# Zero-filling the per-tree sorted-token DRAM buffers during the attention pipeline, ahead of the token scatters

A Trainium2 kernel in raw Bass, reviewed for correctness before it was run.

## The reference

~~~python
import numpy as np
import jax
import jax.numpy as jnp
def _softmax(x, axis=-1):
    return jax.nn.softmax(x, axis=axis)
def _gelu(x):
    return jax.nn.gelu(x, approximate=True)
def _silu(x):
    return jax.nn.silu(x)
def _sigmoid(x):
    return jax.nn.sigmoid(x)
def _layernorm(x, axis=-1, eps=1e-05):
    m = jnp.mean(x, axis=axis, keepdims=True)
    v = jnp.var(x, axis=axis, keepdims=True)
    return (x - m) / jnp.sqrt(v + eps)
def _scatter_add(tgt, idx, src, axis=0):
    return tgt.at[idx].add(src)
def _segment_sum(src, seg, n):
    return jax.ops.segment_sum(src, seg, n)
kernel_name = 'mk_xattn_ffn_d1_seqx_r4_08d96b'
def setup_inputs(seed: int=0):
    np.random.seed(seed)
    _w = jnp.asarray
    def _rec_inputs():
        import jax
        import jax.numpy as jnp
        _rk = jax.random.key(seed)
        x = 7.22e-05 + 1 * jax.random.normal(jax.random.fold_in(_rk, 1), (16, 256, 256), jnp.float32)
        _lenS = 256 - jax.random.randint(jax.random.fold_in(_rk, 7), (16,), 0, max(1, 256 // 4) + 1, jnp.int32)
        _lenS2 = 256 - jax.random.randint(jax.random.fold_in(_rk, 8), (16,), 0, max(1, 256 // 4) + 1, jnp.int32)
        _ctx_1024P = jax.random.normal(jax.random.fold_in(_rk, 11), (16, 16, 256), jnp.float32)
        _ctx_1024c = jax.random.dirichlet(jax.random.fold_in(_rk, 511), 0.3 * jnp.ones((16,), jnp.float32), (16, 256))
        _ctx_1024t = jnp.einsum('bsk,bkd->bsd', _ctx_1024c, _ctx_1024P)
        _ctx_1024t = _ctx_1024t * jax.lax.rsqrt(jnp.mean(jnp.square(_ctx_1024t)) + 1e-12) * 0.953939
        ctx_1024 = 4.13588e-05 + 0.999923 * (_ctx_1024t + 0.3 * jax.random.normal(jax.random.fold_in(_rk, 611), (16, 256, 256), jnp.float32))
        return (x, ctx_1024)
    x, ctx_1024 = _rec_inputs()
    def _L0_xattn_setup():
        import jax, jax.numpy as jnp
        import numpy as np
        N_HEADS = 16
        D_MODEL = 256
        D_K = D_MODEL // N_HEADS
        key = jax.random.key(seed)
        ks = jax.random.split(key, 7)
        b, n = (4, 512)
        s = 0.02
        return {'Q': jax.random.normal(ks[0], (b, n, D_MODEL), jnp.float32), 'K': jax.random.normal(ks[1], (b, n, D_MODEL), jnp.float32), 'V': jax.random.normal(ks[2], (b, n, D_MODEL), jnp.float32), 'w_q': jax.random.normal(ks[3], (D_MODEL, D_MODEL), jnp.float32) * s, 'w_k': jax.random.normal(ks[4], (D_MODEL, D_MODEL), jnp.float32) * s, 'w_v': jax.random.normal(ks[5], (D_MODEL, D_MODEL), jnp.float32) * s, 'w_o': jax.random.normal(ks[6], (D_MODEL, D_MODEL), jnp.float32) * s}
    _L0_xattn_all = _L0_xattn_setup()
    _L0_xattn_in = {k: v for k, v in _L0_xattn_all.items() if k in ('w_q', 'w_k', 'w_v', 'w_o')}
    del _L0_xattn_all
    def _L0_ffn_setup():
        import jax, jax.numpy as jnp
        import numpy as np
        LATENT = 256
        LEAF_W = 64
        DEPTH = 4
        N_LEAVES = 2 ** DEPTH
        N_NODES = 2 ** DEPTH - 1
        B, S = (4, 512)
        def _fff_params(key, prefix):
            ks = jax.random.split(key, 4)
            d, h, l, n = (LATENT, LEAF_W, N_LEAVES, N_NODES)
            s_in = 1.0 / np.sqrt(d).astype(np.float32)
            s_h = 1.0 / np.sqrt(h).astype(np.float32)
            return {f'{prefix}_node_w': jax.random.normal(ks[0], (n, d), jnp.float32) * s_in, f'{prefix}_node_b': jax.random.normal(ks[1], (n,), jnp.float32) * s_in, f'{prefix}_w1': jax.random.normal(ks[2], (l, d, h), jnp.float32) * s_in, f'{prefix}_b1': jnp.zeros((l, h), jnp.float32), f'{prefix}_w2': jax.random.normal(ks[3], (l, h, d), jnp.float32) * s_h, f'{prefix}_b2': jnp.zeros((l, d), jnp.float32)}
        def _fff(x, node_w, node_b, w1, b1, w2, b2):
            Bx, Sx, D = x.shape
            xf = x.reshape(-1, D)
            N = xf.shape[0]
            cur = jnp.zeros((N,), jnp.int32)
            for _ in range(DEPTH):
                pw = node_w[cur]
                score = jnp.einsum('nd,nd->n', xf, pw) + node_b[cur]
                cur = 2 * cur + 1 + (score >= 0).astype(jnp.int32)
            leaf = cur - N_NODES
            sel = jax.nn.one_hot(leaf, N_LEAVES, dtype=xf.dtype)
            hidden_all = jax.nn.relu(jnp.einsum('nd,ldh->lnh', xf, w1) + b1[:, None, :])
            hidden = hidden_all * sel.T[:, :, None]
            out = jnp.einsum('lnh,lho->no', hidden, w2) + sel @ b2
            return out.reshape(Bx, Sx, D)
        key = jax.random.key(seed)
        kx, kq, kk, kv = jax.random.split(key, 4)
        inp = {'x': jax.random.normal(kx, (B, S, LATENT), jnp.float32)}
        inp.update(_fff_params(kq, 'q'))
        inp.update(_fff_params(kk, 'k'))
        inp.update(_fff_params(kv, 'v'))
        return inp
    _L0_ffn_all = _L0_ffn_setup()
    _L0_ffn_in = {k: v for k, v in _L0_ffn_all.items() if k in ('q_node_w', 'q_node_b', 'q_w1', 'q_b1', 'q_w2', 'q_b2', 'k_node_w', 'k_node_b', 'k_w1', 'k_b1', 'k_w2', 'k_b2', 'v_node_w', 'v_node_b', 'v_w1', 'v_b1', 'v_w2', 'v_b2')}
    del _L0_ffn_all
    return {'x': x, 'ctx_1024': ctx_1024, 'L0_xattn_w_q': _L0_xattn_in['w_q'], 'L0_xattn_w_k': _L0_xattn_in['w_k'], 'L0_xattn_w_v': _L0_xattn_in['w_v'], 'L0_xattn_w_o': _L0_xattn_in['w_o'], 'L0_ffn_q_node_w': _L0_ffn_in['q_node_w'], 'L0_ffn_q_node_b': _L0_ffn_in['q_node_b'], 'L0_ffn_q_w1': _L0_ffn_in['q_w1'], 'L0_ffn_q_b1': _L0_ffn_in['q_b1'], 'L0_ffn_q_w2': _L0_ffn_in['q_w2'], 'L0_ffn_q_b2': _L0_ffn_in['q_b2'], 'L0_ffn_k_node_w': _L0_ffn_in['k_node_w'], 'L0_ffn_k_node_b': _L0_ffn_in['k_node_b'], 'L0_ffn_k_w1': _L0_ffn_in['k_w1'], 'L0_ffn_k_b1': _L0_ffn_in['k_b1'], 'L0_ffn_k_w2': _L0_ffn_in['k_w2'], 'L0_ffn_k_b2': _L0_ffn_in['k_b2'], 'L0_ffn_v_node_w': _L0_ffn_in['v_node_w'], 'L0_ffn_v_node_b': _L0_ffn_in['v_node_b'], 'L0_ffn_v_w1': _L0_ffn_in['v_w1'], 'L0_ffn_v_b1': _L0_ffn_in['v_b1'], 'L0_ffn_v_w2': _L0_ffn_in['v_w2'], 'L0_ffn_v_b2': _L0_ffn_in['v_b2']}
def reference(x, ctx_1024, L0_xattn_w_q, L0_xattn_w_k, L0_xattn_w_v, L0_xattn_w_o, L0_ffn_q_node_w, L0_ffn_q_node_b, L0_ffn_q_w1, L0_ffn_q_b1, L0_ffn_q_w2, L0_ffn_q_b2, L0_ffn_k_node_w, L0_ffn_k_node_b, L0_ffn_k_w1, L0_ffn_k_b1, L0_ffn_k_w2, L0_ffn_k_b2, L0_ffn_v_node_w, L0_ffn_v_node_b, L0_ffn_v_w1, L0_ffn_v_b1, L0_ffn_v_w2, L0_ffn_v_b2):
    import jax
    import jax.numpy as jnp
    def _L0_xattn_ref(Q, K, V, w_q, w_k, w_v, w_o):
        import jax, jax.numpy as jnp
        import numpy as np
        N_HEADS = 16
        D_MODEL = 256
        D_K = D_MODEL // N_HEADS
        b, n, _ = Q.shape
        q = (Q @ w_q.T).reshape(b, n, N_HEADS, D_K).transpose(0, 2, 1, 3)
        k = (K @ w_k.T).reshape(b, n, N_HEADS, D_K).transpose(0, 2, 1, 3)
        v = (V @ w_v.T).reshape(b, n, N_HEADS, D_K).transpose(0, 2, 1, 3)
        scores = jnp.einsum('bhqd,bhkd->bhqk', q, k) / jnp.sqrt(jnp.float32(D_K))
        causal = jnp.tril(jnp.ones((n, n), dtype=bool))
        scores = jnp.where(causal[None, None], scores, -jnp.inf)
        weights = jax.nn.softmax(scores, axis=-1)
        attn = jnp.einsum('bhqk,bhkd->bhqd', weights, v)
        attn = attn.transpose(0, 2, 1, 3).reshape(b, n, D_MODEL)
        return attn @ w_o.T
    def _L0_ffn_ref(x, q_node_w, q_node_b, q_w1, q_b1, q_w2, q_b2, k_node_w, k_node_b, k_w1, k_b1, k_w2, k_b2, v_node_w, v_node_b, v_w1, v_b1, v_w2, v_b2):
        import jax, jax.numpy as jnp
        import numpy as np
        LATENT = 256
        LEAF_W = 64
        DEPTH = 4
        N_LEAVES = 2 ** DEPTH
        N_NODES = 2 ** DEPTH - 1
        B, S = (4, 512)
        def _fff_params(key, prefix):
            ks = jax.random.split(key, 4)
            d, h, l, n = (LATENT, LEAF_W, N_LEAVES, N_NODES)
            s_in = 1.0 / np.sqrt(d).astype(np.float32)
            s_h = 1.0 / np.sqrt(h).astype(np.float32)
            return {f'{prefix}_node_w': jax.random.normal(ks[0], (n, d), jnp.float32) * s_in, f'{prefix}_node_b': jax.random.normal(ks[1], (n,), jnp.float32) * s_in, f'{prefix}_w1': jax.random.normal(ks[2], (l, d, h), jnp.float32) * s_in, f'{prefix}_b1': jnp.zeros((l, h), jnp.float32), f'{prefix}_w2': jax.random.normal(ks[3], (l, h, d), jnp.float32) * s_h, f'{prefix}_b2': jnp.zeros((l, d), jnp.float32)}
        def _fff(x, node_w, node_b, w1, b1, w2, b2):
            Bx, Sx, D = x.shape
            xf = x.reshape(-1, D)
            N = xf.shape[0]
            cur = jnp.zeros((N,), jnp.int32)
            for _ in range(DEPTH):
                pw = node_w[cur]
                score = jnp.einsum('nd,nd->n', xf, pw) + node_b[cur]
                cur = 2 * cur + 1 + (score >= 0).astype(jnp.int32)
            leaf = cur - N_NODES
            sel = jax.nn.one_hot(leaf, N_LEAVES, dtype=xf.dtype)
            hidden_all = jax.nn.relu(jnp.einsum('nd,ldh->lnh', xf, w1) + b1[:, None, :])
            hidden = hidden_all * sel.T[:, :, None]
            out = jnp.einsum('lnh,lho->no', hidden, w2) + sel @ b2
            return out.reshape(Bx, Sx, D)
        q = _fff(x, q_node_w, q_node_b, q_w1, q_b1, q_w2, q_b2)
        k = _fff(x, k_node_w, k_node_b, k_w1, k_b1, k_w2, k_b2)
        v = _fff(x, v_node_w, v_node_b, v_w1, v_b1, v_w2, v_b2)
        scale = 1.0 / np.sqrt(LATENT).astype(np.float32)
        attn = jax.nn.softmax(jnp.einsum('bqd,bkd->bqk', q, k) * scale, axis=-1)
        return jnp.einsum('bqk,bkd->bqd', attn, v)
    x = x + _L0_xattn_ref(_layernorm(x, axis=-1), ctx_1024, ctx_1024, L0_xattn_w_q, L0_xattn_w_k, L0_xattn_w_v, L0_xattn_w_o)
    x = x + _L0_ffn_ref(_layernorm(x, axis=-1), L0_ffn_q_node_w, L0_ffn_q_node_b, L0_ffn_q_w1, L0_ffn_q_b1, L0_ffn_q_w2, L0_ffn_q_b2, L0_ffn_k_node_w, L0_ffn_k_node_b, L0_ffn_k_w1, L0_ffn_k_b1, L0_ffn_k_w2, L0_ffn_k_b2, L0_ffn_v_node_w, L0_ffn_v_node_b, L0_ffn_v_w1, L0_ffn_v_b1, L0_ffn_v_w2, L0_ffn_v_b2)
    return x
_drawn_inputs = setup_inputs
def setup_inputs(seed=0):
    import zlib
    import numpy as np
    out = dict(_drawn_inputs(seed))
    spreads = {'L0_ffn_q_b1': (0.0, 0.8),
     'L0_ffn_q_b2': (0.0, 0.8),
     'L0_ffn_k_b1': (0.0, 0.8),
     'L0_ffn_k_b2': (0.0, 0.8),
     'L0_ffn_v_b1': (0.0, 0.594),
     'L0_ffn_v_b2': (0.0, 0.315)}
    factors = {'L0_xattn_w_q': 8.0,
     'L0_xattn_w_k': 8.0,
     'L0_ffn_q_node_b': 7.64,
     'L0_ffn_q_w1': 2.822,
     'L0_ffn_k_node_b': 8.0,
     'L0_ffn_k_w1': 2.752,
     'L0_ffn_v_node_b': 2.772}
    for name, (base, spread) in spreads.items():
        noise = np.random.default_rng([zlib.crc32(name.encode()), seed]).standard_normal(out[name].shape)
        drawn = base * np.exp(spread * noise) if base else spread * noise
        out[name] = jnp.asarray(drawn.astype(out[name].dtype))
    for name, factor in factors.items():
        out[name] = (out[name] * factor).astype(out[name].dtype)
    return out
~~~

## The kernel before

This version produced NaN or inf:

~~~text
NonfiniteError: xs_dram0 has 8960 nan elements, 13.671875%
~~~

Parts that the change does not touch are left out, as marked.

~~~python
from contextlib import ExitStack
import concourse.bass as bass
import numpy as np
from concourse import mybir
FP, BF, FR, I32 = mybir.dt.float32, mybir.dt.bfloat16, mybir.dt.float32r, mybir.dt.int32
ALU, ACT, AX = mybir.AluOpType, mybir.ActivationFunctionType, mybir.AxisListType
P = 128
NB, S, D = 16, 256, 256
T = S // P
C = D // P
NH = 16
DK = D // NH
HQ = 32 // DK
PARTS = 4
KS = PARTS * DK
KM = KS + 2
TREES, LEAVES, NODES, HID = 3, 16, 15, 64
TL = TREES * LEAVES
RUN = P
NTOK = NB * S
BLOCKS = (NTOK - LEAVES) // RUN + LEAVES
BLOCKS += -BLOCKS % 8
ROWS = BLOCKS * RUN
EPS = 1e-5
NEG = -3.0e38
SC = DK ** -0.5
SC2 = D ** -0.5
PAIRS = NH // 2
STACKS = 5
LAG = 3
RING = 3
NAL = 22
PIECES = 4
U = 4
UP = 4
PAIRB = BLOCKS // 2
W2, B1 = C * HID, C * HID + D
WROW = B1 + 1
HORDER = [8 * c + 2 * g + par for c in range(C) for par in range(HQ) for g in range(4)]
def build(nc, x, ctxT, wqT, wkT, wvT, woT, nodeT, nodeb, leafw1, leafw2, out):
    ctx = ExitStack()
    scope = ExitStack()
    with ctx:
        def sb(name, shape, dt=FP, at=ctx):
            return at.enter_context(nc.sbuf_tensor(name, shape, dt))
        def sem(name):
            return ctx.enter_context(nc.semaphore(name))
        def sems(name, n=2):
            return [sem(f"{name}{i}") for i in range(n)]
        xs_dram = [nc.dram_tensor(f"xs_dram{t}", [ROWS, D], FP, kind="Internal").ap() for t in range(TREES)]
        parts_dram = [nc.dram_tensor(f"parts_dram{i}", [2, C, 2, P, S], FP, kind="Internal").ap() for i in range(2)]
        ys_dram = [nc.dram_tensor(f"ys_dram{t}", [ROWS, D], FP, kind="Internal").ap() for t in range(TREES)]
        x1_dram = nc.dram_tensor("x1_dram", [NTOK, D], FP, kind="Internal").ap()
        ident = sb("ident", [P, P])
        identb = sb("identb", [P, P], BF)
        mask2 = sb("mask2", [P, 2 * P], BF)
        trib = sb("trib", [P, P], BF)
        onesb = sb("onesb", [P, P], BF)
        xn2s = [sb(f"xn2s{i}", [P, T, D]) for i in range(RING)]
        wl0 = sb("wl0", [P, LEAVES, WROW])
        place = sb("place", [P, NB * T * TREES], I32)
        cnt = [sb(f"cnt{i}", [P, TL]) for i in range(2)]
        cnt_i = sb("cnt_i", [P, TL], I32)
        pages = [sb(f"pages{i}", [P, TL], I32) for i in range(2)]
        ends = [sb(f"ends{i}", [P, TL]) for i in range(2)]
        shift = [sb(f"shift{i}", [P, TL]) for i in range(2)]
        smask, lidx, npg, npsum, first, moved, delta, dstep, inside0, inside1, owner, owned = (
            sb(n, [P, TL]) for n in ("smask", "lidx", "npg", "npsum", "first", "moved", "delta", "dstep",
                                     "inside0", "inside1", "owner", "owned"))
        pgno_i, lidx_i = sb("pgno_i", [P, 1], I32), sb("lidx_i", [P, TL], I32)
        pgno = sb("pgno", [P, 1])
        rk, over, jump, base, row, own = (sb(n, [P, T, TL]) for n in ("rk", "over", "jump", "base", "row", "own"))
        placef = sb("placef", [P, T * TREES])
        leafcol = sb("leafcol", [P, TREES])
        leafdiag = sb("leafdiag", [P, TREES, BLOCKS], BF)
        blockleaf = sb("blockleaf", [P, TREES * BLOCKS], I32)
        pairs = [ctx.enter_context(nc.psum_tensor(f"banks{i}", [P, 2, 512], FP)) for i in range(4)]
        banks = [pairs[i // 2][:, i % 2, :] for i in range(8)]
        def at(name, shape, dt=FP):
            return sb(name, shape, dt, scope)
        wq, wk, wv, wo = (at(n, [P, C, D]) for n in ("wq", "wk", "wv", "wo"))
        ndT = at("ndT", [P, C, TREES * NODES])
        ndb = at("ndb", [P, T, TREES * NODES])
        xt = [at(f"xt{i}", [P, T, D]) for i in range(2)]
        ct = [at(f"ct{i}", [P, C, S]) for i in range(2)]
        xr = [at(f"xr{i}", [P, T, D]) for i in range(2)]
        xn = [at(f"xn{i}", [P, T, D]) for i in range(2)]
        xnT = at("xnT", [P, C * S])
        q_hi, q_lo, k_hi, k_lo = ([at(f"{n}{i}", [P, C, S], FR) for i in range(2)]
                                  for n in ("q_hi", "q_lo", "k_hi", "k_lo"))
        q4 = [at(f"q4{i}", [KM, NH, S], FR) for i in range(2)]
        k4 = [at(f"k4{i}", [KM, NH, S], FR) for i in range(2)]
        vp = [at(f"vp{i}", [P, T, NH, 32]) for i in range(2)]
        pt = at("pt", [P, NH, 384])
        mneg = [at(f"mneg{i}", [P, T, NH]) for i in range(2)]
        m_hi, m_lo = at("m_hi", [NH, S], FR), at("m_lo", [NH, S], FR)
        nd = [at(f"nd{i}", [P, C * S]) for i in range(HQ)]
        rden = [at(f"rden{i}", [P, T * C * 4]) for i in range(HQ)]
        arow = at("arow", [P, T, D])
        aT = at("aT", [P, C * S])
        x1 = [at(f"x1{i}", [P, T, D]) for i in range(2)]
        xn2T = at("xn2T", [P, C * S])
        st1, st2 = at("st1", [P, T, 6]), at("st2", [P, T, 6])
        mv1, mv2 = at("mv1", [P, T, 2]), at("mv2", [P, T, 2])
        ve1, ve2, rs1, rs2 = (at(n, [P, T]) for n in ("ve1", "ve2", "rs1", "rs2"))
        mhalf = at("mhalf", [P, T])
        sc = at("sc", [P, T, TREES * NODES])
        g2 = at("g2", [P, T * TREES, NODES, 2])
        l2, l3 = at("l2", [P, T * TREES, 4]), at("l3", [P, T * TREES, 8])
        oh = [at(f"oh{i}", [P, T * TREES * LEAVES], BF) for i in range(2)]
        scope.close()
        wb = [sb(f"wb{i}", [P, 2, WROW]) for i in range(UP)]
        xb = [sb(f"xb{i}", [P, 2, D]) for i in range(UP)]
        xbT = [sb(f"xbT{i}", [P, C, 2, P]) for i in range(2)]
        hT = [[sb(f"hT{i}_{e}", [P, P]) for e in range(2)] for i in range(2)]
        yb = [sb(f"yb{i}", [P, 2, D]) for i in range(UP)]
        q_all, k_all = (sb(n, [P, NB, T * D]) for n in ("q_all", "k_all"))
        ffn = ExitStack()
        wl = [wl0] + [sb(f"wl{t}", [P, LEAVES, WROW], FP, ffn) for t in range(1, TREES)]
        ffn.close()
        pidx = [sb(f"pidx{i}", [P, T * TREES], I32) for i in range(U)]
        qr, kr, vr = ([sb(f"{n}{i}", [P, T, D]) for i in range(U)] for n in ("qr", "kr", "vr"))
        qT, kT = ([sb(f"{n}{i}", [P, C * S]) for i in range(2)] for n in ("qT", "kT"))
        pr = [sb(f"pr{i}", [P, T, S]) for i in range(2)]
        prT = [sb(f"prT{i}", [P, T, S]) for i in range(2)]
        m2, mb2, sum2, rsum2 = ([sb(f"{n}{i}", [P, T]) for i in range(2)]
                                for n in ("m2", "mb2", "sum2", "rsum2"))
        x1r = [sb(f"x1r{i}", [P, T, D]) for i in range(U)]
        res = [sb(f"res{i}", [P, T, D]) for i in range(U)]
        consts, weights = sem("consts"), sem("weights")
        wt_late, w_pad = sems("wt_late", TREES), sem("w_pad")
        x_in, c_in, xr_in = sems("x_in"), sems("c_in"), sems("xr_in")
        (stats1, aggr1, var1, rstd1, xn_done, xnT_ps, xnT_sb, q_ps, qh_sb, ql_sb, k_ps, kh_sb, kl_sb,
         v_ps, v_sb, s_ps, max_sb, mT_ps, mh_sb, ml_sb, st_ps, exp_sb, sel_sb, pv_ps, nd_sb, ndT_ps, rden_sb, a_sb, aT_ps, aT_sb,
         wo_ps, x1_sb, stats2, aggr2, var2, rstd2, xn2_sb, xn2T_ps, xn2T_sb, node_ps, sc_sb,
         g_step, lvl2, lvl3, oh_sb, rank_ps, alloc, alloc_const) = (
            sem(n) for n in
            ("stats1 aggr1 var1 rstd1 xn_done xnT_ps xnT_sb q_ps qh_sb ql_sb k_ps kh_sb kl_sb "
             "v_ps v_sb s_ps max_sb mT_ps mh_sb ml_sb st_ps exp_sb sel_sb pv_ps nd_sb ndT_ps rden_sb a_sb aT_ps aT_sb "
             "wo_ps x1_sb stats2 aggr2 var2 rstd2 xn2_sb xn2T_ps xn2T_sb node_ps sc_sb "
             "g_step lvl2 lvl3 oh_sb rank_ps alloc alloc_const").split())
        stacked = [sems(f"stacked_r{r}_") for r in range(4)]
        unloaded = sems("unloaded")
        passed = sem("passed")
        m_row, k_ones = sem("m_row"), sem("k_ones")
        x1_out = sems("x1_out")
        owned_sb, leafcol_sb, leafdiag_sb, leaf_ps, leaves = (
            sem(n) for n in "owned_sb leafcol_sb leafdiag_sb leaf_ps leaves".split())
        scat = [sems(f"scat{t}_", RING) for t in range(TREES)]
        (xbT_ps, xbT_sb, h_ps, h_sb, y_ps, y_sb, w_cp, hT_one, hT_pad) = (
            sem(n) for n in "xbT_ps xbT_sb h_ps h_sb y_ps y_sb w_cp hT_one hT_pad".split())
        xb_in, y_out = sems("xb_in", UP), sems("y_out", UP)
        q_in, k_in = sem("q_in"), sem("k_in")
        qk_in, v_in = sems("qk_in", U), sems("v_in", U)
        (idx_cp, tq_ps, qT_sb, tk_ps, kT_sb, s2_ps, m2_sb, mb2_sb, e2_sb, rs2_sb, pT_ps, pT_sb, o_ps,
         res_sb) = (sem(n) for n in ("idx_cp tq_ps qT_sb tk_ps kT_sb s2_ps m2_sb mb2_sb e2_sb rs2_sb "
                                     "pT_ps pT_sb o_ps res_sb").split())
        x1r_in, r_out = sems("x1r_in", U), sems("r_out", U)
        def ge(eng, semaphore, value):
            if not isinstance(value, int) or value > 0:
                eng.wait_ge(semaphore, value)
        def apart(eng):
            eng.sem_inc(passed)
        def pipeline(step):
            for b in range(-3, NB + 3):
                step(b, b // 2, b % 2)
        def al(m, k):
            return NAL * m + k
        def scattered(eng, tree, m):
            eng.wait_ge(scat[tree][m % RING], 16 * T * (m // RING + 1))
        def has(b, k):
            return 0 <= b + k < NB
        def upto(b, k):
            return min(b + k + 1, NB)
        def ge_edge(eng, semaphore, b, k):
            ge(eng, semaphore, upto(b, k))
        NCONST = 11
        NALC = 11
        S_BANKS, ST_BANKS, W_BANKS, G6, G7 = pairs[0], pairs[1], banks[4:6], banks[6], banks[7]
        block = ctx.enter_context(nc.Block())
        @block.sync
        def _(sp):
            def load_x(b, s):
                ge(sp, xn_done, T * (b - 1))
                sp.dma_start(xt[s][:], x[bass.ds(b * S, S), :].rearrange("(t p) d -> p t d", p=P)).then_inc(x_in[s], 16)
            def load_c(b, s):
                ge(sp, v_ps, b - 1)
                sp.dma_start(ct[s][:], ctxT[bass.ds(b * D, D), :].rearrange("(c p) k -> p c k", p=P)).then_inc(c_in[s], 16)
            def load_xr(b, s):
                ge(sp, x1_sb, b - 1)
                sp.dma_start(xr[s][:], x[bass.ds(b * S, S), :].rearrange("(t p) d -> p t d", p=P)).then_inc(xr_in[s], 16)
            def unload(b, n, s, m):
                hi, lo, hi_sem, lo_sem = ((q_hi, q_lo, qh_sb, ql_sb), (k_hi, k_lo, kh_sb, kl_sb))[m]
                if m == 0:
                    for r in range(4):
                        ge(sp, stacked[r][s], 16 * STACKS * n)
                sp.wait_ge(hi_sem, b + 1)
                sp.wait_ge(lo_sem, b + 1)
                for r, part in enumerate((hi, lo)):
                    sp.dma_start(parts_dram[s][m, :, r].rearrange("c p k -> p c k"), part[s][:].bitcast(FP)).then_inc(unloaded[s], 16)
            def stack(b, s, r, ms=(0, 1)):
                ge(sp, st_ps, PAIRS * (b - 2) + 2 * r + 2)
                c, par = r // HQ, r % HQ
                hs = slice(4 * r, 4 * r + 4)
                def rows(m, r0, r1):
                    return parts_dram[s][m, c, r0:r1].rearrange("r (d h e) k -> (r d) h e k", h=4, e=HQ)[:, :, par, :]
                for m, full, at_row, src in ((0, q4, 0, rows(0, 0, 2)), (0, q4, 2, rows(0, 1, 2)), (0, q4, 3, rows(0, 0, 1)),
                                             (1, k4, 0, rows(1, 0, 2)), (1, k4, 2, rows(1, 0, 2))):
                    if m in ms:
                        sp.dma_start(full[s][DK * at_row:DK * at_row + src.shape[0], hs, :].bitcast(FP), src).then_inc(stacked[r][s], 16)
            def step(b, n, u):
                early = b == -3
                if b == 0:
                    sp.dma_start(wl0[:, :, 0:W2], leafw1[0]).then_inc(wt_late[0], 16)
                    sp.wait_ge(w_pad, 1)
                    sp.dma_start(wl0[0:HID + 1, :, W2:WROW], leafw2[0]).then_inc(wt_late[0], 16)
                if has(b, 3) and not early:
                    load_x(b + 3, 1 - u)
                if has(b, 1):
                    stack(b + 1, 1 - u, 2)
                if has(b, 1):
                    stack(b + 1, 1 - u, 3)
                if has(b, 2):
                    unload(b + 2, n + 1, u, 0)
                if has(b, -1):
                    load_xr(b - 1, 1 - u)
                if has(b, -2):
                    ge(sp, x1_sb, b - 1)
                    sp.dma_start(x1_dram[bass.ds((b - 2) * S, S), :].rearrange("(t p) d -> p t d", p=P),
                                 x1[u][:]).then_inc(x1_out[u], 16)
                if has(b, 2):
                    sp.wait_ge(unloaded[u], 64 * (n + 1) + 32)
                    unload(b + 2, n + 1, u, 1)
                    stack(b + 2, u, 0, ms=(0,))
                    sp.wait_ge(unloaded[u], 64 * (n + 2))
                    stack(b + 2, u, 0, ms=(1,))
                if has(b, 3) and not early:
                    load_c(b + 3, 1 - u)
                if has(b, 2):
                    stack(b + 2, u, 1)
            load_x(0, 0)
            load_c(0, 0)
            sp.wait_ge(consts, NCONST)
            pipeline(step)
            for s in range(2):
                sp.wait_ge(x1_out[s], 16 * (NB // 2))
            def load_table(t, k):
                ls = slice(k * LEAVES // PIECES, (k + 1) * LEAVES // PIECES)
# ... lines 249 to 251 left out
            def pair_rows(ap, g):
                return ap[bass.ds(g * 2 * RUN, 2 * RUN), :].rearrange("(o p) d -> p o d", p=P)
            def load_pair(tree, i, w):
                g = i * UP + w
                ge(sp, xbT_ps, g + 1 - UP)
                sp.dma_start(xb[w][:], pair_rows(xs_dram[tree], g - tree * PAIRB)).then_inc(xb_in[w], 16)
            def store_pair(tree, i, w):
                g = i * UP + w
                sp.wait_ge(y_sb, g + 1)
                sp.dma_start(pair_rows(ys_dram[tree], g - tree * PAIRB), yb[w][:]).then_inc(y_out[w], 16)
            K = PAIRB // UP
# ... lines 263 to 275 left out
            def rows(ap, b):
                return ap[bass.ds(b * S, S), :].rearrange("(t p) d -> p t d", p=P)
            def load_qk(i, u):
                b = i * U + u
# ... lines 280 to 308 left out
        def _(pe):
            mm = nc.tensor.matmul
            def project(ps, w, actT):
                for o in range(C):
                    for c in range(C):
                        last = mm(ps[:, o * S:o * S + S], w[:, c, o * P:o * P + P], actT(c),
                                  start=(c == 0), stop=(c == C - 1))
                return last
            def scores(b, n, u, j):
                if j % 2 == 0:
# ... lines 319 to 324 left out
                for e in range(2):
                    last = mm(S_BANKS[:, e, P:S + P], identb[:], mask2[:], start=False, stop=True)
                last.then_inc(s_ps, 1)
            def scores_T(b, u, p):
# ... lines 329 to 338 left out
            def weigh(b, u, r):
# ... lines 340 to 343 left out
                if r < HQ:
                    ge(pe, *((a_sb, HQ * (b - 1) + 1) if par == 0 else (aT_sb, b)))
                for kt in range(T):
                    for g in range(4):
                        t = 4 * r + g
                        last = mm(W_BANKS[par][32 * g:32 * g + 32, c * S + kt * P:c * S + S],
                                  vp[u][:, kt, HORDER[t], :],
                                  pt[:, t, 0:S] if kt == 0 else pt[:, t, S:S + P],
                                  start=(kt == 0), stop=(kt == 1))
                last.then_inc(pv_ps, 1)
            def rows_of(b, par):
                pe.wait_ge(nd_sb, HQ * (b - 1) + par + 1)
                for t in range(T):
                    for c in range(C):
                        last = nc.tensor.transpose(W_BANKS[par][:, (t * C + c) * P:(t * C + c) * P + P],
                                                   nd[par][:, c * S + t * P:c * S + t * P + P], ident[:])
                last.then_inc(ndT_ps, 1)
            def step(b, n, u):
                for j in range(PAIRS):
# ... lines 363 to 372 left out
                    if j == 0 and has(b, 0):
# ... lines 374 to 376 left out
                        for t in range(T):
                            last = nc.tensor.transpose(G6[0:NH, t * P:t * P + P], mneg[u][:, t, :], ident[:])
                        last.then_inc(mT_ps, 1)
                    if j == 1 and has(b, 2):
# ... lines 381 to 385 left out
                    if j == 2 and has(b, -3):
                        pe.wait_ge(oh_sb, b - 2)
                        ge(pe, ml_sb, upto(b, 0))
                        o = oh[1 - u]
                        mm(G6[:, 128:128 + TL], trib[:], o[:, 0:TL], start=True, stop=True)
                        mm(G6[:, 192:192 + TL], trib[:], o[:, TL:2 * TL], start=True, stop=False)
                        mm(G6[:, 192:192 + TL], onesb[:], o[:, 0:TL], start=False, stop=True)
                        mm(G6[:, 256:256 + TL], onesb[:], o[:, 0:TL], start=True, stop=False)
                        mm(G6[:, 256:256 + TL], onesb[:], o[:, TL:2 * TL], start=False, stop=True
                           ).then_inc(rank_ps, 1)
                    if j == 3 and has(b, 2):
# ... lines 397 to 402 left out
                    if j == 4 and has(b, -2):
# ... lines 404 to 407 left out
                        for t in range(T):
                            for c in range(C):
                                last = nc.tensor.transpose(G6[:, c * S + t * P:c * S + t * P + P],
                                                           xn2s[(b - 2) % RING][:, t, c * P:c * P + P], ident[:])
                        last.then_inc(xn2T_ps, 1)
                    if j == 5 and has(b, 1):
# ... lines 414 to 424 left out
                    if j == 6 and has(b, -1):
                        pe.wait_ge(a_sb, HQ * b)
                        for t in range(T):
                            for c in range(C):
                                last = nc.tensor.transpose(W_BANKS[1][:, c * S + t * P:c * S + t * P + P],
                                                           arow[:, t, c * P:c * P + P], ident[:])
                        last.then_inc(aT_ps, 1)
                    if j == 6 and has(b, -2):
# ... lines 433 to 447 left out
                    if j == 7 and has(b, 3):
# ... lines 449 to 452 left out
                        for t in range(T):
                            for c in range(C):
                                last = nc.tensor.transpose(G6[:, c * S + t * P:c * S + t * P + P],
                                                           xn[1 - u][:, t, c * P:c * P + P], ident[:])
                        last.then_inc(xnT_ps, 1)
            pe.wait_ge(consts, NCONST)
            pe.wait_ge(weights, 16 * 7)
            pipeline(step)
            pe.wait_ge(leafdiag_sb, TREES)
            pe.wait_ge(x1_sb, NB)
            mm(G7[:, 0:TREES * BLOCKS], onesb[:], leafdiag[:].rearrange("p r b -> p (r b)"),
               start=True, stop=True).then_inc(leaf_ps, 1)
            G = TREES * PAIRB
            def block_T(i, u):
# ... lines 467 to 469 left out
                for c in range(C):
                    for e in range(2):
                        at0 = (c * 2 + e) * P
                        last = nc.tensor.transpose(banks[u % 2][:, at0:at0 + P], xb[u][:, e, c * P:c * P + P], ident[:])
                last.then_inc(xbT_ps, 1)
            def block_h(i, u):
# ... lines 476 to 508 left out
            def transposes(i, u):
                b = i * U + u
                pe.wait_ge(qk_in[u], 32 * (i + 1))
                for ps, src, done, free in ((banks[0], qr[u], tq_ps, qT_sb), (banks[1], kr[u], tk_ps, kT_sb)):
                    ge(pe, free, b)
                    for t in range(T):
                        for c in range(C):
                            last = nc.tensor.transpose(ps[:, c * S + t * P:c * S + t * P + P],
                                                       src[:, t, c * P:c * P + P], ident[:])
                    last.then_inc(done, 1)
            def scores(i, u):
                b, w = i * U + u, u % 2
# ... lines 521 to 528 left out
            def probs_T(i, u):
# ... lines 530 to 532 left out
                for qt in range(T):
                    for kt in range(T):
                        last = nc.tensor.transpose(banks[4 + w][:, kt * S + qt * P:kt * S + qt * P + P],
                                                   pr[w][:, qt, kt * P:kt * P + P], ident[:])
                last.then_inc(pT_ps, 1)
            def values(i, u):
# ... lines 539 to 563 left out
        def _(act):
# ... lines 565 to 617 left out
            for t in range(T):
                act.dma_start(ndb[:, t, :], nodeb.to_broadcast([P, TREES * NODES])).then_inc(weights, 16)
            pipeline(step)
            act.wait_ge(hT_one, 4)
# ... lines 622 to 679 left out
        def _(v):
# ... lines 681 to 695 left out
            def divide(b, par):
# ... lines 697 to 701 left out
                nc.vector.tensor_tensor(arow[:].rearrange("p t (m e c) -> p (t m) e c", e=HQ, c=DK)[:, :, par, :],
                                        heads[:, :, 0:DK],
                                        rden[par][:].unsqueeze(2).to_broadcast([P, T * C * 4, DK]),
                                        ALU.mult).then_inc(a_sb, 1)
            def low_part(b, u, hi, lo, hi_sem, lo_sem):
# ... lines 707 to 773 left out
            def tree(b, n, u):
# ... lines 775 to 782 left out
                R = T * TREES
                src = g2[:, :, 0, :]
                for lvl, (dst, done) in enumerate(((l2[:], lvl2), (l3[:], lvl3),
                                                   (oh[u][:].rearrange("p (r l) -> p r l", l=LEAVES), oh_sb))):
                    m = 2 << lvl
                    if done is oh_sb:
                        ge(v, rank_ps, b - 3)
                        if b >= 4:
                            v.wait_ge(alloc, al(b - 4, 18))
                    nc.vector.tensor_tensor(dst.rearrange("p r (m e) -> p r m e", e=2),
                                            src.unsqueeze(3).to_broadcast([P, R, m, 2]),
                                            g2[:, :, m - 1:2 * m - 1, :], ALU.mult).then_inc(done, 1)
                    if done is not oh_sb:
                        v.wait_ge(done, b - 1)
                    src = dst
            def allocate(m, j):
                s = m % 2
                tt, ts, stt = nc.vector.tensor_tensor, nc.vector.tensor_scalar, nc.vector.scalar_tensor_tensor
                def by_half(tile):
                    return tile[:].unsqueeze(1).to_broadcast([P, T, TL])
                if j == 3:
                    if m == 0:
# ... lines 805 to 807 left out
                    tt(rk[:], G6[:, 128:256].rearrange("p (t m) -> p t m", t=T)[:, :, 0:TL], by_half(cnt[s]),
                       ALU.add).then_inc(alloc, 1)
                    stt(cnt_i[:], G6[:, 256:256 + TL], float(RUN - 1), cnt[s][:], ALU.add, ALU.add).then_inc(alloc, 1)
                    tt(cnt[1 - s][:], G6[:, 256:256 + TL], cnt[s][:], ALU.add).then_inc(alloc, 1)
                if j == 4:
                    v.wait_ge(alloc, al(m, 2))
                    ts(pages[1 - s][:], cnt_i[:], RUN.bit_length() - 1, None, ALU.logical_shift_right).then_inc(alloc, 1)
                    stt(over[:], rk[:], 1.0 / RUN, by_half(pages[s]), ALU.mult, ALU.is_ge).then_inc(alloc, 1)
                    v.wait_ge(alloc, al(m, 4))
                    tt(npg[:], pages[1 - s][:], pages[s][:], ALU.subtract).then_inc(alloc, 1)
                    v.wait_ge(alloc, al(m, 6))
                    nc.vector.tensor_tensor_scan(npsum[:], smask[:], npg[:], 0.0, ALU.mult, ALU.add).then_inc(alloc, 1)
                if j == 5:
                    v.wait_ge(alloc, al(m, 7))
                    last = ends[s][:].rearrange("p (r l) -> p r l", l=LEAVES)[:, :, LEAVES - 1:LEAVES]
                    tt(ends[1 - s][:].rearrange("p (r l) -> p r l", l=LEAVES), npsum[:].rearrange("p (r l) -> p r l", l=LEAVES),
                       last.to_broadcast([P, TREES, LEAVES]), ALU.add).then_inc(alloc, 1)
                    v.wait_ge(alloc, al(m, 8))
                    tt(first[:], ends[1 - s][:], npg[:], ALU.subtract).then_inc(alloc, 1)
# ... lines 827 to 830 left out
                if j == 6:
# ... lines 832 to 838 left out
                    v.wait_ge(alloc, al(m, 14))
                    stt(row[:], base[:], float(RUN), rk[:], ALU.mult, ALU.add).then_inc(alloc, 1)
                    ts(inside0[:], first[:], pgno[:, 0:1], None, ALU.is_le).then_inc(alloc, 1)
                    v.wait_ge(alloc, al(m, 16))
# ... lines 843 to 853 left out
                    nc.vector.tensor_copy(place[:, m * T * TREES:(m + 1) * T * TREES], placef[:]).then_inc(alloc, 1)
            v.wait_ge(consts, NCONST)
            v.wait_ge(weights, 16 * 7)
            pipeline(step)
# ... lines 858 to 863 left out
            for r in range(TREES):
                nc.vector.tensor_scalar(leafdiag[:, r, :], ident[:, 0:BLOCKS], leafcol[:, r:r + 1], None,
                                        ALU.mult).then_inc(leafdiag_sb, 1)
            v.wait_ge(leaf_ps, 1)
# ... lines 868 to 884 left out
            K = PAIRB // UP
            for tree in range(TREES):
                v.wait_ge(wt_late[tree], 32 if tree == 0 else 32 * PIECES)
                for u in range(UP):
                    take_weights(tree, tree * K, u)
# ... lines 890 to 916 left out
                ge(v, r_out[u], 16 * i)
                for t in range(T):
                    nc.vector.scalar_tensor_tensor(res[u][:, t, :], banks[6 + w][:, t * D:t * D + D],
                                                   rsum2[w][:, t:t + 1], x1r[u][:, t, :],
                                                   ALU.mult, ALU.add).then_inc(res_sb, 1)
            def finals(i, more):
                for u in range(U):
                    if u + 2 < U or more:
                        copy_kT(i + (u + 2) // U, (u + 2) % U)
                    copy_pT(i, u)
                    if u + 1 < U or more:
                        maxima(i + (u + 1) // U, (u + 1) % U)
                    finish(i, u)
            copy_kT(0, 0)
            maxima(0, 0)
            copy_kT(0, 1)
            finals(0, True)
            with v.Fori(1, NB // U - 1) as i:
                finals(i, True)
            finals(NB // U - 1, False)
        @block.gpsimd
        def _(gp):
            pool = nc.gpsimd
            for tile, value in ((ident, 0.0), (mask2, 0.0), (trib, 1.0), (onesb, 1.0), (mhalf, -0.5),
                                (vp[0], 1.0), (vp[1], 1.0)):
                pool.memset(tile[:], value).then_inc(consts, 1)
            gp.wait_ge(consts, 7)
            pool.affine_select(out=ident[:], in_=ident[:], compare_op=ALU.not_equal, fill=1.0, base=0,
                               pattern=[[-1, P]], channel_multiplier=1).then_inc(consts, 1)
            m2v = mask2[:].rearrange("p (e k) -> p e k", e=2)
            pool.affine_select(out=m2v, in_=m2v, compare_op=ALU.is_ge, fill=NEG, base=0,
                               pattern=[[0, 2], [-1, P]], channel_multiplier=1).then_inc(consts, 1)
            pool.affine_select(out=trib[:], in_=trib[:], compare_op=ALU.is_gt, fill=0.0, base=0,
                               pattern=[[1, P]], channel_multiplier=-1).then_inc(consts, 1)
            gp.wait_ge(consts, 10)
            pool.tensor_copy(identb[:], ident[:]).then_inc(consts, 1)
            gp.wait_ge(consts, NCONST)
            def late_consts():
                for tile, value in ((cnt[0], 0.0), (pages[0], 0), (ends[0], 0.0), (shift[0], 0.0), (owner, 0.0), (smask, 1.0)):
                    pool.memset(tile[:], value).then_inc(alloc_const, 1)
                pool.iota(pgno_i[:], pattern=[[0, 1]], base=0, channel_multiplier=1).then_inc(alloc_const, 1)
                pool.iota(lidx_i[:], pattern=[[0, TREES], [1, LEAVES]], base=0, channel_multiplier=0).then_inc(alloc_const, 1)
                gp.wait_ge(alloc_const, 8)
                pool.memset(smask[:].rearrange("p (r l) -> p r l", l=LEAVES)[:, :, 0:1], 0.0).then_inc(alloc_const, 1)
                pool.tensor_copy(pgno[:], pgno_i[:]).then_inc(alloc_const, 1)
                pool.tensor_copy(lidx[:], lidx_i[:]).then_inc(alloc_const, 1)
                gp.wait_ge(alloc_const, 11)
                pool.memset(wl0[HID:P, :, W2:WROW], 0.0).then_inc(w_pad, 1)
                gp.wait_ge(w_pad, 1)
            def rsqrt(b, aggr, mv, ve, var_sem, rs, rstd_sem, prev_read):
                gp.wait_ge(aggr, T * (b + 1))
                ge(gp, *prev_read)
                apart(gp)
                pool.tensor_scalar(ve[:], mv[:, :, 1], EPS, None, ALU.add).then_inc(var_sem, 1)
                gp.wait_ge(var_sem, b + 1)
                pool.tensor_tensor(rs[:], ve[:], mhalf[:], ALU.pow).then_inc(rstd_sem, 1)
            def select(b, p):
                gp.wait_ge(exp_sb, PAIRS * b + p + 1)
                apart(gp)
                for cols in (slice(0, P), slice(S, S + P)):
                    dg = pt[:, 2 * p:2 * p + 2, cols]
                    last = pool.affine_select(out=dg, in_=dg, compare_op=ALU.is_ge, fill=0.0, base=0,
                                              pattern=[[0, 2], [1, P]], channel_multiplier=-1)
                last.then_inc(sel_sb, 1)
            def scatter(m, tree):
                gp.wait_ge(alloc, al(m, 22))
                for t in range(T):
                    k = (m * T + t) * TREES + tree
                    gp.indirect_dma_start(xs_dram[tree], bass.IndirectOffsetOnAxis(ap=place[:, k:k + 1], axis=0),
                                          xn2s[m % RING][:, t, :], None).then_inc(scat[tree][m % RING], 16)
            def step(b, n, u):
                for j in range(PAIRS):
                    if j == 7 and b == -2:
                        late_consts()
                    if j in (0, 2, 4) and has(b, -4):
                        scatter(b - 4, j // 2)
                    if j == 1 and has(b, -2):
                        rsqrt(b - 2, aggr2, mv2, ve2, var2, rs2, rstd2, (xn2_sb, T * (b - 2)))
                    if j == 4 and has(b, 3):
                        rsqrt(b + 3, aggr1, mv1, ve1, var1, rs1, rstd1, (xn_done, T * (b + 3)))
                    if j >= LAG and has(b, 0):
                        select(b, j - LAG)
                    if j < LAG and has(b, -1):
                        select(b - 1, j + PAIRS - LAG)
            pipeline(step)
            for tree in range(TREES):
                scatter(NB - 1, tree)
            for s in range(2):
                gp.wait_ge(x1_out[s], 16 * (NB // 2))
            for t in range(1, TREES):
                pool.memset(wl[t][HID:P, :, W2:WROW], 0.0).then_inc(w_pad, 1)
            for tree, (rows_all, done) in enumerate(((q_all, q_in), (k_all, k_in))):
                for s in range(UP):
                    gp.wait_ge(y_out[s], 16 * (tree + 1) * PAIRB // UP)
                for t in range(NB * T):
                    m = t * TREES + tree
                    gp.wait_ge(y_ps, (tree + 1) * PAIRB + t * (PAIRB - 2) // (NB * T))
                    gp.indirect_dma_start(rows_all[:, t // T, (t % T) * D:(t % T) * D + D], None, ys_dram[tree],
                                          bass.IndirectOffsetOnAxis(ap=place[:, m:m + 1], axis=0)).then_inc(done, 16)
            for s in range(UP):
                gp.wait_ge(y_out[s], 16 * TREES * PAIRB // UP)
            def gather(i, u):
                b = i * U + u
                ge(gp, o_ps, b - U + 1)
                ge(gp, v_in[u], 32 * i)
                pool.tensor_copy(pidx[u][:], place[:, bass.ds(b * T * TREES, T * TREES)]).then_inc(idx_cp, 1)
                gp.wait_ge(idx_cp, b + 1)
                apart(gp)
                for t in range(T):
                    m = t * TREES + TREES - 1
                    gp.indirect_dma_start(vr[u][:, t, :], None, ys_dram[TREES - 1],
                                          bass.IndirectOffsetOnAxis(ap=pidx[u][:, m:m + 1], axis=0)
                                          ).then_inc(v_in[u], 16)
            for u in range(U):
                gather(0, u)
            with gp.Fori(1, NB // U) as i:
                for u in range(U):
                    gather(i, u)
def kernel(**a):
# ... lines 1036 to 1045 left out
    def by_dim(w):
        return w.reshape(D, C, NH // C, DK).transpose(0, 1, 3, 2).reshape(D, D)
    arrays = {
        "x": a["x"].reshape(NTOK, D),
# ... lines 1050 to 1057 left out
    args = {k: nc.dram_tensor(k, v.shape, mybir.dt.from_np(v.dtype), kind="ExternalInput").ap()
            for k, v in arrays.items()}
    out = nc.dram_tensor("out", (NTOK, D), FP, kind="ExternalOutput").ap()
    build(nc, **args, out=out)
    r = run(nc, [arrays], core_ids=[0])
    return r.results[0]["out"].reshape(NB, S, D)
~~~

## The change

The feed-forward phase reads whole 128-row pages of `xs_dram`, but the scatters fill only the rows that hold tokens, so the padding rows were never written. This version clears all 48 pages of each tree with DMAs from a zeroed SBUF tile. The clears are spread over the attention pipeline, three or two pages per step. Each scatter waits until every page it could reach has been cleared: `zeroed_first` covers the first 18 pages, and two alternating semaphores cover the rest.

~~~diff
--- before.py
+++ after.py
@@ -80,8 +80,9 @@
             return sb(name, shape, dt, scope)
         wq, wk, wv, wo = (at(n, [P, C, D]) for n in ("wq", "wk", "wv", "wo"))
         ndT = at("ndT", [P, C, TREES * NODES])
         ndb = at("ndb", [P, T, TREES * NODES])
+        zero = at("zero", [P, D])
         xt = [at(f"xt{i}", [P, T, D]) for i in range(2)]
         ct = [at(f"ct{i}", [P, C, S]) for i in range(2)]
         xr = [at(f"xr{i}", [P, T, D]) for i in range(2)]
         xn = [at(f"xn{i}", [P, T, D]) for i in range(2)]
@@ -129,8 +130,9 @@
         res = [sb(f"res{i}", [P, T, D]) for i in range(U)]
         consts, weights = sem("consts"), sem("weights")
         wt_late, w_pad = sems("wt_late", TREES), sem("w_pad")
         x_in, c_in, xr_in = sems("x_in"), sems("c_in"), sems("xr_in")
+        zeroed_first, zeroed = sem("zeroed_first"), sems("zeroed")
         (stats1, aggr1, var1, rstd1, xn_done, xnT_ps, xnT_sb, q_ps, qh_sb, ql_sb, k_ps, kh_sb, kl_sb,
          v_ps, v_sb, s_ps, max_sb, mT_ps, mh_sb, ml_sb, st_ps, exp_sb, sel_sb, pv_ps, nd_sb, ndT_ps, rden_sb, a_sb, aT_ps, aT_sb,
          wo_ps, x1_sb, stats2, aggr2, var2, rstd2, xn2_sb, xn2T_ps, xn2T_sb, node_ps, sc_sb,
          g_step, lvl2, lvl3, oh_sb, rank_ps, alloc, alloc_const) = (
@@ -163,8 +165,10 @@
             eng.sem_inc(passed)
         def pipeline(step):
             for b in range(-3, NB + 3):
                 step(b, b // 2, b % 2)
+        def zero_from(b):
+            return 3 * (b + 2) if b <= 4 else 18 + 2 * (b - 4)
         def al(m, k):
             return NAL * m + k
         def scattered(eng, tree, m):
             eng.wait_ge(scat[tree][m % RING], 16 * T * (m // RING + 1))
@@ -173,9 +177,9 @@
         def upto(b, k):
             return min(b + k + 1, NB)
         def ge_edge(eng, semaphore, b, k):
             ge(eng, semaphore, upto(b, k))
-        NCONST = 11
+        NCONST = 12
         NALC = 11
         S_BANKS, ST_BANKS, W_BANKS, G6, G7 = pairs[0], pairs[1], banks[4:6], banks[6], banks[7]
         block = ctx.enter_context(nc.Block())
         @block.sync
@@ -207,8 +211,14 @@
                 for m, full, at_row, src in ((0, q4, 0, rows(0, 0, 2)), (0, q4, 2, rows(0, 1, 2)), (0, q4, 3, rows(0, 0, 1)),
                                              (1, k4, 0, rows(1, 0, 2)), (1, k4, 2, rows(1, 0, 2))):
                     if m in ms:
                         sp.dma_start(full[s][DK * at_row:DK * at_row + src.shape[0], hs, :].bitcast(FP), src).then_inc(stacked[r][s], 16)
+            def zero_pages(b):
+                k = 3 if b <= 3 else 2
+                done = zeroed_first if b <= 3 else zeroed[b % 2]
+                for tree in range(TREES):
+                    sp.dma_start(xs_dram[tree][zero_from(b) * RUN:zero_from(b + 1) * RUN, :].rearrange("(p r) d -> p r d", p=P),
+                                 zero[:].unsqueeze(1).to_broadcast([P, k, D])).then_inc(done, 16)
             def step(b, n, u):
                 early = b == -3
                 if b == 0:
                     sp.dma_start(wl0[:, :, 0:W2], leafw1[0]).then_inc(wt_late[0], 16)
@@ -221,8 +231,10 @@
                 if has(b, 1):
                     stack(b + 1, 1 - u, 3)
                 if has(b, 2):
                     unload(b + 2, n + 1, u, 0)
+                if b >= -2:
+                    zero_pages(b)
                 if has(b, -1):
                     load_xr(b - 1, 1 - u)
                 if has(b, -2):
                     ge(sp, x1_sb, b - 1)
@@ -936,20 +948,20 @@
             finals(NB // U - 1, False)
         @block.gpsimd
         def _(gp):
             pool = nc.gpsimd
-            for tile, value in ((ident, 0.0), (mask2, 0.0), (trib, 1.0), (onesb, 1.0), (mhalf, -0.5),
+            for tile, value in ((ident, 0.0), (mask2, 0.0), (trib, 1.0), (onesb, 1.0), (mhalf, -0.5), (zero, 0.0),
                                 (vp[0], 1.0), (vp[1], 1.0)):
                 pool.memset(tile[:], value).then_inc(consts, 1)
-            gp.wait_ge(consts, 7)
+            gp.wait_ge(consts, 8)
             pool.affine_select(out=ident[:], in_=ident[:], compare_op=ALU.not_equal, fill=1.0, base=0,
                                pattern=[[-1, P]], channel_multiplier=1).then_inc(consts, 1)
             m2v = mask2[:].rearrange("p (e k) -> p e k", e=2)
             pool.affine_select(out=m2v, in_=m2v, compare_op=ALU.is_ge, fill=NEG, base=0,
                                pattern=[[0, 2], [-1, P]], channel_multiplier=1).then_inc(consts, 1)
             pool.affine_select(out=trib[:], in_=trib[:], compare_op=ALU.is_gt, fill=0.0, base=0,
                                pattern=[[1, P]], channel_multiplier=-1).then_inc(consts, 1)
-            gp.wait_ge(consts, 10)
+            gp.wait_ge(consts, 11)
             pool.tensor_copy(identb[:], ident[:]).then_inc(consts, 1)
             gp.wait_ge(consts, NCONST)
             def late_consts():
                 for tile, value in ((cnt[0], 0.0), (pages[0], 0), (ends[0], 0.0), (shift[0], 0.0), (owner, 0.0), (smask, 1.0)):
@@ -978,8 +990,12 @@
                     last = pool.affine_select(out=dg, in_=dg, compare_op=ALU.is_ge, fill=0.0, base=0,
                                               pattern=[[0, 2], [1, P]], channel_multiplier=-1)
                 last.then_inc(sel_sb, 1)
             def scatter(m, tree):
+                if m == 0:
+                    gp.wait_ge(zeroed_first, 16 * TREES * 6)
+                else:
+                    gp.wait_ge(zeroed[(m + 3) % 2], 16 * TREES * ((m + 1) // 2))
                 gp.wait_ge(alloc, al(m, 22))
                 for t in range(T):
                     k = (m * T + t) * TREES + tree
                     gp.indirect_dma_start(xs_dram[tree], bass.IndirectOffsetOnAxis(ap=place[:, k:k + 1], axis=0),
~~~

## The check

The check is the build for the chip, then a run in the instruction-level simulator with its race detector on. The run must end, and the outputs must be finite and agree with the reference within bounds. The ways it can end:

A. it passes
B. a data race: two accesses to the same memory (SBUF, PSUM or DRAM) that nothing orders, a PSUM bank conflict among them
C. a semaphore race: a wait that different increments can meet, or an increment or clear that is not ordered with a wait and can change what the wait sees
D. deadlock or hang: instructions wait on each other for ever, whether the build finds the cycle, the simulator stops, or the run times out
E. NaN or inf turns up in an output or on the way
F. wrong values: finite, but they differ from the reference by more than the check allows
G. a read of memory that was never written or still holds another tile's data, or an access out of bounds
H. the build refuses the kernel: no space, an operand or instruction that the hardware rules do not allow, or a check of the builder such as low-precision accumulation
I. the chip stops the program with an error

## The review, before the run

**Coverage.** BLOCKS is (4096-16)//128 + 16 = 47, padded to 48. `zero_from` runs 0, 3, …, 18 for b = -2..4, then rises by 2 to `zero_from(19)` = 48. The `k` in `zero_pages` matches each span, so every page is cleared once per tree.

After batch m a tree has opened at most (256(m+1)-16)//128 + 16 = 2m+17 pages. The pages cleared through b = m+3 number 2m+18, so no scatter reaches an uncleared page. This assumes the race check sees the scatter's actual rows.

**Counts.** `zeroed_first` gets 6 × 3 × 16 = 288, and its only wait asks for 288. Scatter m ≥ 1 waits on `zeroed[(m+3)%2]` for 48·((m+1)//2), which is exactly the sum through `zero_pages(m+3)`. The last wait is 384, from b = 4, 6, …, 18. `consts` gets 8 memsets, 3 selects and 1 copy, so waits of 8, 11 and 12 are right.

**Shapes and space.** The destination `"(p r) d -> p r d"` and the broadcast source are both [128, k, 256]. A repeated source is legal. One more KiB brings the first phase to about 202,000 bytes per partition, under 208 KiB.

**Deadlock.** Scatter m in gpsimd step m+4 needs the sync engine's step m+3. That step needs `st_ps` from scores that depend only on earlier selects. No cycle was found.

**Reuse of `zeroed`.** Clears b and b+2 increment the same semaphore. The wait for clear b must therefore be passed, or clear b must be complete, before clear b+2 is issued. The Trainium skill's DMA page warns that two in-flight DMAs on one semaphore can fill each other's count, and that completions on one queue are not FIFO.

In mid-pipeline the order holds. Before `zero_pages(b)` the sync engine runs `stack(b + 1, 1 - u, 3)`, which waits for `st_ps` ≥ 8b. The last scores of batch b-1 need `pt` freed by batch b-2's last weighing. That needs `select(b-2, 7)`, which gpsimd issues after `scatter(b-5, 0)`.

From b = 15 on, `has(b, 1)` is false and that wait disappears. What remains is `ge(sp, x1_sb, b - 1)` from the previous step. Take b = 18:
- The sync engine issues `zero_pages(18)` after `x1_sb` ≥ 16.
- `scatter(13, 0)`, gpsimd step 17, j = 0, waits for `zeroed[0]` ≥ 336, meant to be clears 4 through 16.
- The next gpsimd work is `rsqrt(15)`, which itself follows x1 of batch 15. The scatter's completion is also not on the path to x1(15).

So nothing orders the wait for 336 before the increments of clear 18. Clear 18's 48 could stand in for an unfinished part of clear 16 if the two can be in flight together. Clear 16 against `scatter(11, 0)` (288) and clear 17 against `scatter(12, 0)` look the same. This is the least trusted place.

**SBUF reuse of `zero`.** `zero` lives in `scope`, whose space is handed out again. It starts about 8912 bytes into the scope: four 2048-byte weights plus two 360-byte tables. The `wb` tiles are 3080 bytes each, so `wb[2]` and `wb[3]` overlap it.

The vector engine fills those in `take_weights(tree, tree * K, u)` for tree 0 after `leaf_ps` and `wt_late[0]`. Neither visible wait follows clears 17 and 18, which read `zero`. Only gpsimd waits on `zeroed`. This is a second ordering hole, later in the run, and it depends on bump allocation and on `take_weights`, which is not shown. The 1 KiB shift changes no other overlap that matters.

**NaN and values.** Padding rows become zero and their outputs are never gathered, so the earlier NaN should be gone.

By timing alone the clears probably finish early, so a check that ignored ordering could pass. One that follows ordering should stop at the semaphore first, in the last pipeline steps, before the weight tiles are written.

A 0.14, B 0.26, C 0.49, D 0.02, E 0.02, F 0.02, G 0.02, H 0.02, I 0.01

Forecast: C

## The result

The version failed with a data race.

~~~text
RaceCondition: Single-core race (core 0)
WRITE(wb2) without proper synchronization with prior op READ(zero) that updates zeroed0 to 384, but this WRITE only waited on zeroed0 >= 336. The prior op is SDMA packets on HWDGE queue of SP (qSPDynamicHW) engines 0,1,2,3,4,5,6,7,8,9,10,11,12,13,14,15 (#512 on engine 0).
Prior Instruction I-846 :  SP DMACopy out=[dt.float32@xs_dram2_set+1507328:[[256, 256], [1, 1], [1, 256]]] in=[dt.float32@zero_set:[[256, 128], [0, 2], [1, 256]]] queue=qSPDynamicHW mode=Copy oob_is_err=True cce_op=AluOpType.bypass single_packet=False ant_dge_precooked=False  update:S[zeroed0]+=16
Current Instruction I-8639 : DVE TensorCopy out=[dt.float32@wb2_set+385:[[770, 128], [1, 385]]] in=[dt.float32@wl0_set:R[DVE_tmp_8644][[6160, 128], [1, 385]]]  update:S[w_cp]++1
  F
~~~

## The repair

A later version passed the same check. Against the failing version:

~~~diff
--- before.py
+++ after.py
@@ -51,18 +51,19 @@
         parts_dram = [nc.dram_tensor(f"parts_dram{i}", [2, C, 2, P, S], FP, kind="Internal").ap() for i in range(2)]
         ys_dram = [nc.dram_tensor(f"ys_dram{t}", [ROWS, D], FP, kind="Internal").ap() for t in range(TREES)]
         x1_dram = nc.dram_tensor("x1_dram", [NTOK, D], FP, kind="Internal").ap()
         ident = sb("ident", [P, P])
         identb = sb("identb", [P, P], BF)
         mask2 = sb("mask2", [P, 2 * P], BF)
         trib = sb("trib", [P, P], BF)
         onesb = sb("onesb", [P, P], BF)
         xn2s = [sb(f"xn2s{i}", [P, T, D]) for i in range(RING)]
+        zero = sb("zero", [P, D])
         wl0 = sb("wl0", [P, LEAVES, WROW])
         place = sb("place", [P, NB * T * TREES], I32)
         cnt = [sb(f"cnt{i}", [P, TL]) for i in range(2)]
         cnt_i = sb("cnt_i", [P, TL], I32)
         pages = [sb(f"pages{i}", [P, TL], I32) for i in range(2)]
         ends = [sb(f"ends{i}", [P, TL]) for i in range(2)]
         shift = [sb(f"shift{i}", [P, TL]) for i in range(2)]
         smask, lidx, npg, npsum, first, moved, delta, dstep, inside0, inside1, owner, owned = (
             sb(n, [P, TL]) for n in ("smask", "lidx", "npg", "npsum", "first", "moved", "delta", "dstep",
@@ -75,19 +76,18 @@
         leafdiag = sb("leafdiag", [P, TREES, BLOCKS], BF)
         blockleaf = sb("blockleaf", [P, TREES * BLOCKS], I32)
         pairs = [ctx.enter_context(nc.psum_tensor(f"banks{i}", [P, 2, 512], FP)) for i in range(4)]
         banks = [pairs[i // 2][:, i % 2, :] for i in range(8)]
         def at(name, shape, dt=FP):
             return sb(name, shape, dt, scope)
         wq, wk, wv, wo = (at(n, [P, C, D]) for n in ("wq", "wk", "wv", "wo"))
         ndT = at("ndT", [P, C, TREES * NODES])
         ndb = at("ndb", [P, T, TREES * NODES])
-        zero = at("zero", [P, D])
         xt = [at(f"xt{i}", [P, T, D]) for i in range(2)]
         ct = [at(f"ct{i}", [P, C, S]) for i in range(2)]
         xr = [at(f"xr{i}", [P, T, D]) for i in range(2)]
         xn = [at(f"xn{i}", [P, T, D]) for i in range(2)]
         xnT = at("xnT", [P, C * S])
         q_hi, q_lo, k_hi, k_lo = ([at(f"{n}{i}", [P, C, S], FR) for i in range(2)]
                                   for n in ("q_hi", "q_lo", "k_hi", "k_lo"))
         q4 = [at(f"q4{i}", [KM, NH, S], FR) for i in range(2)]
         k4 = [at(f"k4{i}", [KM, NH, S], FR) for i in range(2)]
@@ -267,18 +267,21 @@
                 g = i * UP + w
                 ge(sp, xbT_ps, g + 1 - UP)
                 sp.dma_start(xb[w][:], pair_rows(xs_dram[tree], g - tree * PAIRB)).then_inc(xb_in[w], 16)
             def store_pair(tree, i, w):
                 g = i * UP + w
                 sp.wait_ge(y_sb, g + 1)
                 sp.dma_start(pair_rows(ys_dram[tree], g - tree * PAIRB), yb[w][:]).then_inc(y_out[w], 16)
             K = PAIRB // UP
             for tree in range(TREES):
+                if tree == 0:
+                    sp.wait_ge(zeroed[0], 16 * TREES * 8)
+                    sp.wait_ge(zeroed[1], 16 * TREES * 7)
                 for m in range(NB - RING, NB):
                     scattered(sp, tree, m)
                 for i in range(tree * K, tree * K + K):
                     for w in range(UP):
                         load_pair(tree, i, w)
                         if i > 0:
                             store_pair((i - 1) // K, i - 1, w)
                         if tree == 0 and i > 0 and w % 2 == 1 and (i - 1) * UP // 2 + w // 2 < 2 * PIECES:
                             k = (i - 1) * UP // 2 + w // 2
~~~

## Which parts matter

Each of these was run through the same check:

- only the part of the repair at lines 60 to 60 (from `wl0 = sb("wl0", [P, LEAVES, WROW])`) of the failing version: was refused by the build ("ValueError: Tensor name 'zero' already used (TensorDebugInfo(tensor_name='zero', format='NC', shape=VecI64([128, 256]))) /   line 1078, in kernel: build(nc, **args, out=out) /   line 85, in build: zero = at("zero", [P, D])")
- only the part of the repair at lines 276 to 276 (from `for m in range(NB - RING, NB):`) of the failing version: failed with a data race, as before
- the repair without its part at lines 84 to 84 (from `zero = at("zero", [P, D])`) of the failing version: was refused by the build ("ValueError: Tensor name 'zero' already used (TensorDebugInfo(tensor_name='zero', format='NC', shape=VecI64([128, 256]))) /   line 1081, in kernel: build(nc, **args, out=out) /   line 85, in build: zero = at("zero", [P, D])")
- the repair without its part at lines 276 to 276 (from `for m in range(NB - RING, NB):`) of the failing version: passed the check

## Why

**The cause.** The change allocates the source tile of the clears in the short-lived scope, with `zero = at("zero", [P, D])`. After `scope.close()` the same SBUF bytes are given out again, first to `wb = [sb(f"wb{i}", [P, 2, WROW]) for i in range(UP)]`. The last clears may still be reading the bytes when the vector engine writes weights there.

**The overlap.** The four weight tiles `wq` to `wo` take 4 × 2048 bytes per partition. `ndT` and `ndb` take 360 bytes each, so `zero` covers about bytes 8912 to 9936 of the scope. Each `wb` tile is 2 × 385 × 4 = 3080 bytes, so `wb2` covers about 6160 to 9240 and its second row starts at about 7700. That row meets the first 328 bytes of `zero`. The reported write is exactly that row, `wb2_set+385:[[770, 128], [1, 385]]`. `wb3` covers most of the rest of `zero`.

**The read.** The prior instruction writes `xs_dram2` from element 1507328, which is row 5888, page 46. `zero_from(18)` is 18 + 2 × 14 = 46, so this is `zero_pages(18)`, tree 2. Clears 4, 6, …, 18 are eight, each adding 3 × 16 = 48 to `zeroed[0]`, which gives 384.

**The missing order.** On gpsimd, `scatter(13, 0)` waits for 48 × 7 = 336 on `zeroed[0]`. It stands ahead of `rsqrt(15, …)`, which is a likely path by which the vector engine inherits 336. The only wait for 384 is in `scatter(NB - 1, tree)`, after the pipeline. Its completion goes to `scat`, on which the sync engine waits before loading `xb`. The visible waits before the vector engine's first `take_weights(tree, tree * K, u)` are on `leaf_ps` and `wt_late[0]`; neither follows the last clear. The checker says the same: the write "only waited on zeroed0 >= 336".

**What repairs it.** Declaring `zero` with `sb` beside `xn2s`, and deleting the `at` line, gives it space that lives to the end of the kernel. No later tile then lies over it, so the conflicting write no longer exists. This is a cure and not a way of quieting the checker; it holds 1 KiB per partition through the second phase. The two declaration edits are one move. The `sb` line without the deletion of the `at` line leaves two declarations, and the build refuses with "Tensor name 'zero' already used".

**What does not matter.** The added `sp.wait_ge(zeroed[0], 16 * TREES * 8)` and its partner for 336 on `zeroed[1]` do not cure the race. Added alone they leave it as before, because they hold the sync engine and not the vector engine's write to `wb`. The repair without them passes. They are also redundant for the loads: `scattered(sp, tree, m)` for the last three batches already follows scatters 14 and 15, which waited for 336 on `zeroed[1]` and 384 on `zeroed[0]`. A wait for these counts on the vector engine before `take_weights` would also order the write; not run.

**Not settled.** Two clears on one `zeroed` semaphore may be in flight together late in the pipeline. The passing runs leave those increments and the scatter waits unchanged, so the check accepts them. Whether an order in lines left out closes that suspicion, or the checker does not count it, is not shown. The message names one read only; clear 17 also reads `zero`, but no run reports it separately.

## On a chip

The hazard is real on a chip: the Trainium skill's page "DMA: Bandwidth & Descriptors" gives the completion semaphore as the ordering to rely on, so a slow clear could read weight values in place of zeros. By the visible code those finite values would land in padding rows that no gather through `place` fetches, so the output would probably survive. No chip run is shown.

## The review in hindsight

The review named this cause, under "SBUF reuse of `zero`", but chose C. Its byte offsets, its naming of `wb[2]`, and its step "Neither visible wait follows clears 17 and 18" all fit the tool's message, which names `wb2` and a read by clear 18.

The step that misled it is "One that follows ordering should stop at the semaphore first", drawn from "So nothing orders the wait for 336 before the increments of clear 18". The earlier sentence is not shown to be false. The later one took for granted that the check would object to two DMAs of one SP queue sharing a semaphore. The repair without its added waits changes no increment and no wait, and it passes, so the check does not object to these clears.

The runs show only that the check does not report that suspicion, not that an order exists. The reuse of `zero`, by contrast, could be established more firmly: `scope.close()`, the tile sizes, and the single wait for 384 inside `scatter(NB - 1, tree)` show an overwrite that the visible waits do not order. It deserved the larger chance.

## What to carry to other kernels

When a change puts a new tile into a region that is later released and allocated again, list the readers of that tile that may still be in flight and find, for each engine writing there next, the wait that follows them. Before a compute engine writes over it, a DMA source counts as in use until its completion semaphore reaches the full count, and a wait on some other engine does not protect the bytes unless the writing engine in turn waits for something that follows it. If a constant is read until the end of a phase, giving it space that no later tile is given removes this reuse for the price of its bytes.
